# A change to a kernel

A Trainium2 kernel in raw Bass. Each change is traced through the code before it is run; then its result is given, and at the end why.

## The inputs

From the reference program:

~~~python
kernel_name = 'mk_flamingo_gated_d2_seqx_r8_46d15c'
~~~

The reference program's inputs, by name, type and shape:

~~~text
x: float32 [2, 256, 128]
ctx_1024: float32 [2, 512, 128]
mask_1x1xSxS2_bk0: bool [1, 1, 256, 512]
mask_BxSxS2_bk1: bool [2, 256, 512]
g_xattn: float32 [2]
g_ffn: float32 [2]
L0_xattn_Wq: float32 [128, 128]
L0_xattn_bq: float32 [128]
L0_xattn_Wk: float32 [128, 128]
L0_xattn_bk: float32 [128]
L0_xattn_Wv: float32 [128, 128]
L0_xattn_bv: float32 [128]
L0_xattn_Wo: float32 [128, 128]
L0_xattn_bo: float32 [128]
L0_ffn_weight: float32 [128, 128]
L1_xattn_W_Q: float32 [1024, 128]
L1_xattn_b_Q: float32 [1024]
L1_xattn_W_K: float32 [1024, 128]
L1_xattn_b_K: float32 [1024]
L1_xattn_W_V: float32 [1024, 128]
L1_xattn_b_V: float32 [1024]
L1_xattn_W_out: float32 [128, 1024]
L1_xattn_b_out: float32 [128]
L1_ffn_Wg: float32 [128, 32]
L1_ffn_W1: float32 [32, 128, 64]
L1_ffn_W2: float32 [32, 64, 128]
L1_ffn_W3: float32 [32, 128, 64]
L1_ffn_Ws1: float32 [128, 128]
L1_ffn_Ws2: float32 [128, 128]
L1_ffn_Ws3: float32 [128, 128]
~~~

## The kernel

This version passes the check below. Parts that the changes do not touch are left out, as marked.

~~~python
import concourse.bass as bass
from concourse import mybir
from contextlib import ExitStack
F32 = mybir.dt.float32
F32R = mybir.dt.float32r
BF16 = mybir.dt.bfloat16
U8 = mybir.dt.uint8
ALU = mybir.AluOpType
ACT = mybir.ActivationFunctionType
X = mybir.AxisListType.X
P = 128
B, SQ, SK = 2, 256, 512
TOK = B * SQ
NT = TOK // P
NC = B * SK // P
NQ = SQ // P
NK = SK // P
LN_EPS = 1e-5
COL, NCOLS = {}, 0
for _name, _n in (("bq0", 1), ("bk0", 1), ("bq00", 1), ("bk00", 1), ("bq1", 8), ("bk1", 8), ("gates", 4), ("lo_k", 1), ("lo_q", 1),
                  ("neg_half", 4), ("bv0", 1), ("bv1", 8)):
    COL[_name], NCOLS = slice(NCOLS, NCOLS + _n), NCOLS + _n
FAR = 1.7e38
EXPERTS, HID, TOP = 32, 64, 4
CAP = 4 * TOK * TOP // EXPERTS
PAIRS = EXPERTS // 2
HALVES = PAIRS + 1
LEAD = 6
NS, NP, NCOL = 3, 6, 8
NV = 4
NV1 = 3
NKQ = 3
class Block:
    def __init__(self, m, layer, b, g, first):
        self.m, self.layer, self.b, self.g, self.first = m, layer, b, g, first
        self.heads, self.width, self.depth = ((4, 32, 8), (2, 64, 64))[layer]
        self.groups = (4, 8)[layer]
        self.units = self.heads * NQ
        self.end = first + self.units
        last = layer == 1 and b == B - 1 and g == self.groups - 1
        self.mix_at = self.end + (1 if last else (2, 3)[layer])
        late = layer == 1 and b == B - 1 and g >= self.groups - 2
        self.copy_at = self.mix_at + (2 if layer == 1 and not late else 1)
        self.out_at = self.copy_at + (0 if last else 1)
def make_blocks():
    blocks, first = [], 0
    for layer in range(2):
        for b in range(B):
            for g in range((4, 8)[layer]):
                blocks.append(Block(len(blocks), layer, b, g, first))
                first = blocks[-1].end
    return blocks
BLOCKS = make_blocks()
TOTAL = BLOCKS[-1].end
EXPERTS_AT = TOTAL - 1
QUADS = PAIRS // 2
STEPS = QUADS + 1
LN01_AT = 6
L1_AT = BLOCKS[8].first
Y_DONE = {(k.layer, k.b): k.out_at + 1 for k in BLOCKS if k.g == k.groups - 1}
LATE_JOBS = {"ln": 7, "logits": 8, "rank": 14, "turn_gate": 15}
LATE_ROUTER = {3: (0, 1), 5: (3,), 9: (6,), 10: (8, 9, 10), 13: (12,)}
HIDDEN_AT = {e: (e,) for e in range(2 * STEPS)}
HIDDEN_AT.update({STEPS: (), STEPS + 1: (STEPS,), STEPS + 2: (STEPS + 1,), STEPS + 3: (STEPS + 2, STEPS + 3)})
def make_plan():
    before = [("k", 0), ("kn", 0), ("ln", 0, 0), ("q", 0), ("qn", 0)]
    plan = {1: [("v0", 0)]}
    for k in BLOCKS[8:]:
        early = 1 if k.m == 10 else 0
        plan.setdefault(k.first - early - (13 if k.g or k.b else 15), []).append(("k", k.m))
        plan.setdefault(k.first - early - (11 if k.g or k.b else 12), []).append(("q", k.m))
    for n, name in enumerate(("kn", "qn", "v0")):
        plan.setdefault(LN01_AT + 7 + n, []).append((name, 1))
    for two in range(8):
        for half in range(2):
            plan.setdefault(BLOCKS[8 + 2 * two].first - 4 + 4 * half, []).append(("v1", two, half))
    plan.setdefault(18, []).append(("turn_fw",))
    plan.setdefault(LN01_AT + 5, []).append(("ln", 0, 1))
    for k in (BLOCKS[3], BLOCKS[7]):
        plan.setdefault(k.out_at, []).append(("out", k.b))
    for b in range(B):
        for o, job in ((1, ("turn_x", b)), (3, ("rotate", b)), (7, ("turn_xq", b)), (9, ("ffn", b)),
                       (14, ("ln", 2, b))):
            plan.setdefault(Y_DONE[0, b] + o, []).append(job)
    after = {}
    for o, name in ((4, "ln"), (6, "logits"), (12, "rank"), (14, "turn_gate")):
        for b in range(B):
            job = (name, 3, b) if name == "ln" else (name, b)
            if b:
                after.setdefault(LATE_JOBS[name], []).append(job)
            else:
                plan.setdefault(Y_DONE[1, b] + o, []).append(job)
    order = before + [j for t in sorted(plan) for j in plan[t]] + [j for o in sorted(after) for j in after[o]]
    number = {j: n for n, j in enumerate(order)}
    last = [j for o in after for j in after[o]]
    place, count = {}, [0, 0, 0]
    for j in order:
        i = 2 if j == ("logits", 1) else 1 if j in last else number[j] % 2
        place[j] = (i, count[i])
        count[i] += 1
    highs, count = {}, 0
    for j in order:
        if j[0] in ("k", "q", "kn", "qn"):
            count += 1
            highs[j] = count
    after = {o: tuple(js) for o, js in after.items()}
    return before, plan, after, number, place, highs
BEFORE, PLAN, AFTER, NUMBER, PLACE, HIGHS = make_plan()
MORE_ON_ACT = (36, 46, 48, 68, 70, 78, 80, 102, 110, 112)
GATE_SLOTS = 4
RING = 3
LAG = 3
WEIGHTS_AT = dict(zip((88, 90, 92, 94, 96, 98, 106, 107, 109, 110, 112, 113, 115, 116, 118, 119, 122, 123, 124, 125, 126, 127), range(22)))
WEIGHTS_LATER = {0: (22,), 1: (23, 24), 2: (25, 26)}
def on_act(u):
    return u % 2 == 1 or u in MORE_ON_ACT
SPLIT_AT = dict(zip((22, 32, 42, 49, 54, 58, 62, 66, 70, 74, 77, 80),
                    [("ctx", 0), ("ctx", 1)] + [("w1", g) for g in range(8)] + [("ctx", 2), ("ctx", 3)]))
EXPERT_PIECES = (slice(0, 6), slice(6, 12), slice(12, HALVES))
PIECES_FROM = 14
VALUES_AT = {4: (0, (0, 1, 2, 3)), 20: (1, (0,)), 22: (1, (1,)), 29: (1, (2,)), 37: (1, (3,))}
def mixes(k):
    return k.b + 1 if k.layer == 0 else k.m - 5
def turns_of_stack0(m):
    return m // 4 + (1 if m % 4 else 0)
def turns_of_stack(m):
    return (m - 8) // NKQ + 1
def turn_home(u):
    return u % 3 if u < L1_AT else u % 2
def copies_before(i, u):
    return (u - i + 2) // 3
def unit(u):
    k = [k for k in BLOCKS if k.first <= u < k.end][0]
    return (k, *divmod(u - k.first, NQ))
def build(nc, a, out):
    ctx = ExitStack()
    with ctx:
        def sb(name, shape, dt=F32):
            return ctx.enter_context(nc.sbuf_tensor(name, shape, dt))
        def sem(name):
            return ctx.enter_context(nc.semaphore(name))
        bank = [ctx.enter_context(nc.psum_tensor(f"bank{i}", [P, 512], F32)) for i in range(8)]
# ... lines 143 to 146 left out
        job_banks = bank[5:8]
        u_bank, v_bank, moe_bank = (bank[0], bank[2]), (bank[1], bank[3], bank[5]), (bank[4], bank[7])
        ident = sb("ident", [P, P])
        had = sb("had", [P, P])
# ... lines 151 to 155 left out
        neg_half = cols[:, COL["neg_half"]]
        tanh_g = sb("tanh_g", [P, 4])
        warm = sb("warm", [P, 1])
        x_sb = sb("x_sb", [P, NT, P])
        xn = sb("xn", [P, NT, P])
        xnT = sb("xnT", [P, 2, TOK])
        x1_high = sb("x1_high", [P, TOK], F32R)
        x1_low = sb("x1_low", [P, TOK], F32R)
        stats = sb("stats", [P, NT, 6])
        mv = sb("mv", [P, NT, 2])
        veps = sb("veps", [P, NT])
        rstd = sb("rstd", [P, NT])
        tmp = sb("tmp", [P, NQ, P])
        masked = sb("masked", [P, NS, SK])
        probs = sb("probs", [P, NP, SK])
# ... lines 171 to 223 left out
        room = sb("room", [P, NQ])
        sel_b = sb("sel_b", [P, NT, EXPERTS], BF16)
        ex, sc, above, equal, run, sel, kept = (small[:, 64 * i:64 * i + 64].rearrange("p (t e) -> p t e", t=NQ) for i in range(7))
        wgt = small[:, 4 * P - 64:4 * P].rearrange("p (t e) -> p t e", t=NQ)
# ... lines 228 to 231 left out
        def w1_part(n, g):
            return (w1_early if g < 4 else w1_late)[:, g % 4, n, :, :]
        def w1_values(n, g):
            return (w1_early if g < 4 else w1_late)[:, g % 4:g % 4 + 2, n, 2, :]
# ... lines 236 to 240 left out
        hid_high, hid_low = (q1_flat[:, 6 * SQ * i:6 * SQ * (i + 1)].rearrange("p (i t) -> p i t", i=RING) for i in range(2))
        yT = tmp[:, :, :].rearrange("p t c -> p (t c)")
        low_flat = k1_low[:, :, :].rearrange("p i k -> p (i k)")
        query_flat = q1_split[:, :, :, :].rearrange("p i n q -> p (i n q)")
# ... lines 245 to 247 left out
        def expert_step(low, which, d):
            if d < QUADS:
                return homes[3 * d + which][:, 256 * low:256 * low + 256]
            c = 256 * (which % 2) + 128 * low
            return homes[3 * d + which // 2][:, c:c + 128]
        def expert_part(low, which, p):
            d, i = divmod(p, 2)
            return expert_step(low, which, d)[:, i * P:(i + 1) * P]
# ... lines 256 to 268 left out
        scored = sem("scored")
        maxed = sem("maxed")
        exped = sem("exped")
        recipped = sem("recipped")
        normed = sem("normed")
        turned = sem("turned")
        copied = [sem("copied0"), sem("copied1")]
        copied0 = [sem(f"copied0_{i}") for i in range(3)]
        mixed = sem("mixed")
        mix_copied = sem("mix_copied")
        projected_out = sem("projected_out")
        job_done = sem("job_done")
        job_free = [sem("job_free0"), sem("job_free1"), sem("logits_free")]
        half_done = sem("half_done")
        high_ready = sem("high_ready")
        split_step = sem("split_step")
        ctx_split = sem("ctx_split")
        k_staged = [sem("k_staged0"), sem("k_staged1")]
        q_staged = [sem("q_staged0"), sem("q_staged1")]
        stacked0 = [sem(f"stacked0_{i}") for i in range(4)]
        val_ready = sem("val_ready")
        w1_split = sem("w1_split")
        x1_high_ready = sem("x1_high_ready")
        k_stacked = [sem(f"k_stacked{i}") for i in range(NKQ)]
        q_stacked = [sem(f"q_stacked{i}") for i in range(NKQ)]
        q0_ready = sem("q0_ready")
        y_used = sem("y_used")
        bias_scaled = sem("bias_scaled")
        biased = sem("biased")
        xq_ready = sem("xq_ready")
        lmax_ready = sem("lmax_ready")
        sel_ready = sem("sel_ready")
        wgt_ready = sem("wgt_ready")
        gate_staged = sem("gate_staged")
        gate_loaded = [sem(f"gate_loaded{i}") for i in range(GATE_SLOTS)]
        u_ready = sem("u_ready")
        v_ready = sem("v_ready")
        silu_ready = sem("silu_ready")
        prod_ready = sem("prod_ready")
        hid_ready = sem("hid_ready")
        high_hid_ready = sem("high_hid_ready")
        low_hid_ready = sem("low_hid_ready")
        last_low_ready = sem("last_low_ready")
        weights_split = sem("weights_split")
        yT_ready = sem("yT_ready")
        y_turned = sem("y_turned")
        down_done = sem("down_done")
        stored = sem("stored")
        BY_DVE, BY_POOL = ((0, 0), (3, 1)), ((0, 1), (2, 0), (2, 1), (3, 0))
        LN = {(0, 0): 0, (0, 1): 1, (1, 0): 2, (2, 0): 3, (1, 1): 4, (2, 1): 5, (3, 0): 6, (3, 1): 7}
        def ln_tiles(n, b):
            return range(NQ * b, NQ * b + NQ)
        def normed_rows(n, b):
            return (xn_ready, NQ * (BY_DVE.index((n, b)) + 1)) if (n, b) in BY_DVE else (xn_by_pool, NQ * (BY_POOL.index((n, b)) + 1))
        def gated(e):
            return e + 1 - (e + 1) // STEPS
        def jobs_done(groups):
            return 1 + max(n for j, n in NUMBER.items() if (j[0] in ("k", "q") and j[1] - 16 in groups)
                           or (j[0] == "v1" and 2 * j[1] - 8 in groups))
        def freed(job):
            return job_free[PLACE[job][0]], PLACE[job][1] + 1
        staged_k = nc.dram_tensor("staged_k", (B, P, 4, SK), F32R, kind="Internal").ap()
        staged_gate = nc.dram_tensor("staged_gate", (B, PAIRS, 2, SQ), F32, kind="Internal").ap()
        staged_q = nc.dram_tensor("staged_q", (B, P, 4, SQ), F32R, kind="Internal").ap()
        block = ctx.enter_context(nc.Block())
        @block.sync
        def _(sp):
            sp.dma_start(x_sb[:, 0:NQ, :], a["x"][:, 0:NQ, :]).then_inc(ld["x0"], 16)
            sp.dma_start(ctxT[:, 0:SK], a["ctxT"][:, 0:SK]).then_inc(ld["ctx0"], 16)
            sp.dma_start(w0T[:, 0:2, :], a["w0T"][:, 0:2, :]).then_inc(ld["w0"], 16)
            sp.dma_start(fw[:, :], a["L0_ffn_weight"]).then_inc(ld["fw"], 16)
            sp.dma_start(m0_u8[:, :, :], a["mask0"]).then_inc(ld["m0"], 16)
            sp.dma_start(w0T[:, 2:4, :], a["w0T"][:, 2:4, :]).then_inc(ld["w0v"], 16)
            sp.dma_start(x_sb[:, NQ:NT, :], a["x"][:, NQ:NT, :]).then_inc(ld["x1"], 16)
            sp.dma_start(ctxT[:, SK:2 * SK], a["ctxT"][:, SK:2 * SK]).then_inc(ld["ctx1"], 16)
            sp.dma_start(bo0[:, :], a["L0_xattn_bo"].partition_broadcast(P)).then_inc(ld["bo0"], 16)
            sp.dma_start(had[:, :], a["hadamard"]).then_inc(ld["had"], 16)
            def stage_k0(b):
                sp.wait_ge(*freed(("kn", b)))
                for low, src in ((0, k1_high[:, b, :]), (1, k1_low[:, b, :])):
                    sp.dma_start(staged_k[b, :, low::2, :].bitcast(F32),
                                 src.bitcast(F32).unsqueeze(1).to_broadcast([P, 2, SK])).then_inc(k_staged[b], 16)
            def stage_q0(b):
                sp.wait_ge(*freed(("qn", b)))
                for low in range(2):
                    sp.dma_start(staged_q[b, :, 2 * low:2 * low + 2, :].bitcast(F32),
                                 q1_split[:, b, low, :].bitcast(F32).unsqueeze(1).to_broadcast([P, 2, SQ])).then_inc(q_staged[b], 16)
            def stack_k0(k):
                i, c = k.m % 4, 32 * k.g
                sp.wait_ge(k_staged[k.b], 32)
                if k.m >= 4:
                    sp.wait_ge(scored, BLOCKS[k.m - 4].end)
                sp.dma_start(k0[:, i, :].bitcast(F32),
                             staged_k[k.b, c:c + 32, :, :].bitcast(F32).rearrange("c j k -> (c j) k")).then_inc(stacked0[i], 16)
            def stack_q0(k):
                i, c = k.m % 4, 32 * k.g
                sp.wait_ge(q_staged[k.b], 32)
                if k.m >= 4:
                    sp.wait_ge(scored, BLOCKS[k.m - 4].end)
                for h in range(4):
                    sp.dma_start(q0[32 * h:32 * h + 32, i, h, :].bitcast(F32),
                                 staged_q[k.b, c + 8 * h:c + 8 * h + 8, :, :].bitcast(F32)
                                 .rearrange("c j q -> (c j) q")).then_inc(stacked0[i], 16)
# ... lines 372 to 388 left out
            def stack_k(k):
                i, s = k.m % 2, k.m % NKQ
                sp.wait_ge(*freed(("k", k.m)))
                sp.wait_ge(scored, BLOCKS[k.m - NKQ].end)
                for h in range(2):
                    sp.dma_start(k1_both[own[h], s, h, :].bitcast(F32), k1_low[own[h], i, :].bitcast(F32)).then_inc(k_stacked[s], 16)
                    sp.dma_start(k1_both[own[1 - h], s, h, :].bitcast(F32), k1_high[own[h], s, :].bitcast(F32)).then_inc(k_stacked[s], 16)
            def stack_q(k):
                i, s = k.m % 2, k.m % NKQ
                sp.wait_ge(*freed(("q", k.m)))
                sp.wait_ge(scored, BLOCKS[k.m - NKQ].end)
                for h in range(2):
                    sp.dma_start(q1[own[h], s, h, :, :].bitcast(F32),
                                 q1_split[own[h], i, 0, :].bitcast(F32).unsqueeze(1).to_broadcast([64, 2, SQ])).then_inc(q_stacked[s], 16)
                    sp.dma_start(q1_both[own[1 - h], s, h, :].bitcast(F32),
                                 q1_split[own[h], i, 1, :].bitcast(F32)).then_inc(q_stacked[s], 16)
            for t in sorted(PLAN):
                for j in PLAN[t]:
                    if j[0] in ("k", "q") and BLOCKS[j[1]].layer == 1:
                        (stack_k if j[0] == "k" else stack_q)(BLOCKS[j[1]])
                        n = j[1] - PIECES_FROM
                        if j[0] == "q" and 0 <= n < 9:
                            w, name, part = (we1, we3, we2)[n % 3], ("we1", "we3", "we2")[n % 3], EXPERT_PIECES[n // 3]
                            sp.wait_ge(job_done, NUMBER["out", B - 1] + 1)
                            sp.wait_ge(ctx_split, 2 * B)
                            sp.wait_ge(w1_split, 8)
                            sp.wait_ge(mask_ready[1], B * NQ)
                            sp.dma_start(w[:, part, :], a[name][:, part, :]).then_inc(ld[f"moe{n // 3}"], 16)
            def load_gates(b, d):
                n = b * QUADS + d
                if n >= GATE_SLOTS:
                    b_old, d_old = divmod(n - GATE_SLOTS, QUADS)
                    sp.wait_ge(hid_ready, b_old * STEPS + d_old + 1)
                for h in range(2):
                    sp.dma_start(gate_rows[n % GATE_SLOTS][own[h], :].rearrange("p (i t) -> p i t", i=2),
                                 staged_gate[b, 2 * d:2 * d + 2, h, :].partition_broadcast(HID)).then_inc(gate_loaded[n % GATE_SLOTS], 16)
            def store(b):
                sp.wait_ge(y_used, 3 + b)
                sp.dma_start(out.rearrange("b (t p) d -> p b t d", p=P)[:, b, :, :],
                             x_sb[:, NQ * b:NQ * b + NQ, :]).then_inc(stored, 16)
            sp.wait_ge(job_done, jobs_done(range(8)))
            for b in range(B):
                sp.wait_ge(*freed(("turn_gate", b)))
                sp.dma_start(staged_gate[b].rearrange("p h t -> (p h) t"), gateT[b]).then_inc(gate_staged, 16)
                sp.wait_ge(gate_staged, 16 * (b + 1))
                for d in range(QUADS):
                    load_gates(b, d)
            for b in range(B):
                store(b)
            sp.wait_ge(stored, 16 * B)
        @block.gpsimd
        def _(pool):
            late = [0]
            def publish_late(ins):
                late[0] += 1
                ins.then_inc(late_ready, 1)
                pool.wait_ge(late_ready, late[0])
            def rstd_of(n, b):
                pool.wait_ge(var_ready, LN[n, b] + 1)
                ts = ln_tiles(n, b)
                cols = slice(ts[0], ts[-1] + 1)
                pool.tensor_tensor(rstd[:, cols], veps[:, cols], neg_half[:, cols], ALU.pow).then_inc(rstd_ready, 1)
                if (n, b) in BY_POOL:
                    pool.wait_ge(rstd_ready, LN[n, b] + 1)
                    for i in ts:
                        pool.tensor_scalar(xn[:, i, :], x_sb[:, i, :], mv[:, i, 0:1], rstd[:, i:i + 1],
                                           ALU.subtract, ALU.mult).then_inc(xn_by_pool, 1)
            def norm(u):
                pool.wait_ge(recipped, u + 1)
                p = probs[:, u % NP, :]
                pool.tensor_scalar(p, p, rsum[:, u % NCOL:u % NCOL + 1], 1.0, ALU.mult, ALU.mult).then_inc(normed, 1)
            splits = [0]
            def split(high, low, full, ready):
                splits[0] += 1
                pool.tensor_scalar(high, full, 1.0, 1.0, ALU.mult, ALU.mult).then_inc(split_step, 1)
                pool.wait_ge(split_step, splits[0])
                pool.tensor_tensor(low, full, high.bitcast(F32), ALU.subtract).then_inc(ready, 1)
            def split_part(what, n):
                if what == "ctx":
                    if n % 2 == 0:
                        pool.wait_ge(ld[f"ctx{n // 2}"], 16)
                    c = slice(n * SQ, (n + 1) * SQ)
                    split(ctx_high[:, c], ctx_low[:, c], ctxT[:, c], ctx_split)
                else:
                    pool.wait_ge(ld["w1"], 16)
                    if n == 4:
                        pool.wait_ge(scored, TOTAL // 2)
                    split(w1_part(0, n), w1_part(1, n), w1_full[:, n, :, :], w1_split)
# ... lines 477 to 490 left out
            def low_hid(e):
                if e >= 2 * STEPS - 2:
                    return
                cols = 2 * SQ if e % STEPS < QUADS else SQ
                pool.wait_ge(high_hid_ready, e + 1)
                if e >= RING:
                    pool.wait_ge(down_done, e + 1 - RING)
                pool.tensor_tensor(hid_low[:, e % RING, 0:cols], hidT[:, e % RING, 0:cols], hid_high[:, e % RING, 0:cols].bitcast(F32),
                                   ALU.subtract).then_inc(low_hid_ready, 1)
# ... lines 500 to 506 left out
            pool.wait_ge(ld["m0"], 16)
            pool.tensor_scalar(mask0[:, :, :], m0_u8[:, :, :], FAR, -FAR, ALU.mult, ALU.add).then_inc(mask_ready[0], 1)
            pool.wait_ge(fw_ready, 1)
            publish_late(pool.memset(val[:, 1:NV, :, :], 0.0))
            def values(b, g):
                if b:
                    pool.wait_ge(mixed, g + 1)
                pool.wait_ge(*freed(("v0", b)))
                cols_of = [x[:, :, :].rearrange("p k (h j c) -> p k h j c", h=4, j=4)[:, :, :, g, :] for x in (val[:, g, :, :], v_flat)]
                pool.tensor_scalar(cols_of[0], cols_of[1], 1.0, 1.0, ALU.mult, ALU.mult).then_inc(val_ready, 1)
            def scale_bias(layer):
                pool.wait_ge(tanh_ready, 1)
                pool.wait_ge(*((ld["bo1"], 32) if layer else (ld["bo0"], 16)))
                bo = (bo0, bo1)[layer]
                pool.tensor_scalar(bo[:, :], bo[:, :], tanh_g[:, layer:layer + 1], 1.0, ALU.mult, ALU.mult).then_inc(bias_scaled, 1)
            def add_bias(layer, b):
                pool.wait_ge(bias_scaled, layer + 1)
                pool.wait_ge(*normed_rows(2 * layer, b))
                x = x_sb[:, NQ * b:NQ * b + NQ, :]
                pool.tensor_tensor(x, x, (bo0, bo1)[layer][:, :].unsqueeze(1).to_broadcast([P, NQ, P]), ALU.add).then_inc(biased, 1)
            for t in range(-LEAD, TOTAL):
                if 0 <= t + LEAD - 3 < TOTAL:
# ... lines 529 to 555 left out
                if t >= 12 and t % 2 == 0 and t < 12 + 2 * B * NQ:
                    pool.wait_ge(ld["m1"], 16)
                    b, i = divmod((t - 12) // 2, NQ)
                    pool.tensor_scalar(mask1[:, b, i, :], m1_u8[:, b, i, :], -FAR, 0.0, ALU.mult,
                                       ALU.add).then_inc(mask_ready[1], 1)
                if t == TOTAL // 2 + 8:
                    pool.wait_ge(normed, t + LEAD - 2)
# ... lines 563 to 573 left out
        def _(act):
# ... lines 575 to 577 left out
            def exp(u):
                act.wait_ge(maxed, u + 1)
                if u >= NP:
                    act.wait_ge(turned, u - NP + 1)
                if u >= NCOL:
                    act.wait_ge(recipped, u - NCOL + 1)
                c = u % NCOL
                act.activation(probs[:, u % NP, :], masked[:, u % NS, :], ACT.Exp, scale=-1.0,
                               bias=neg_max[:, c:c + 1], accum_out=sums[:, c:c + 1]).then_inc(exped, 1)
            def copy_turned(u):
                k, h, qt = unit(u)
                act.wait_ge(turned, u + 1)
                if k.m >= 2:
                    act.wait_ge(mixed, k.m - 1)
                i = turn_home(u)
                act.activation(probsT[:, k.m % 2, h, :, qt * P:qt * P + P],
                               (turn_bank if k.layer else turn_bank0)[i][:, :].rearrange("p (k q) -> p k q", q=P),
                               ACT.Copy).then_inc((copied if k.layer else copied0)[i], 1)
            def mix_copy(k):
                n = mixes(k)
                act.wait_ge(mixed, k.m + 1)
                if n in (3, 4):
                    act.wait_ge(job_done, NUMBER["out", n - 3] + 1)
                elif n > 4:
                    act.wait_ge(projected_out, n - 4)
                bias = bv1[:, k.g:k.g + 1] if k.layer else bv0[:, 0:1]
                act.activation(mixT[:, n % 2, :], mix_bank[:, 0:SQ], ACT.Identity, bias=bias).then_inc(mix_copied, 1)
            def job(j):
# ... lines 606 to 635 left out
                elif name == "ln":
                    ts = ln_tiles(*j[1:])
                    c = slice(ts[0] * P, (ts[-1] + 1) * P)
                    if j[1] == 2:
                        act.activation(x1_high[:, c], job_bank[:, 0:SQ], ACT.Copy).then_inc(x1_high_ready, 1)
                    elif j[1] == 3:
                        act.activation(xnT[:, 0, c], job_bank[:, 0:SQ], ACT.Copy).then_inc(half_done, 1)
                        act.activation(x1_high[:, c], job_bank[:, 0:SQ], ACT.Copy).then_inc(x1_high_ready, 1)
                    else:
                        act.activation(xnT[:, j[1] % 3, c], job_bank[:, 0:SQ], ACT.Copy).then_inc(free, 1)
                elif name == "turn_x":
                    act.activation(xnT[:, 1, j[1] * SQ:(j[1] + 1) * SQ], job_bank[:, 0:SQ], ACT.Copy).then_inc(free, 1)
                elif name == "turn_fw":
                    act.activation(fwT[:, :], job_bank[:, 0:P], ACT.Copy).then_inc(free, 1)
                elif name == "turn_xq":
                    act.activation(xqT[:, :], job_bank[:, 0:SQ], ACT.Copy).then_inc(free, 1)
                elif name == "logits":
                    act.wait_ge(lmax_ready, j[1] + 1)
# ... lines 654 to 657 left out
                elif name == "turn_gate":
                    act.activation(gateT[j[1]], job_bank[0:EXPERTS, 0:SQ], ACT.Copy).then_inc(free, 1)
            act.wait_ge(warm_ready, 1)
            act.activation(warm[:, :], warm[:, :], ACT.Exp)
            act.wait_ge(ld["cols"], 16)
            for j in BEFORE:
                job(j)
            act.activation(tanh_g[:, :], gates[:, :], ACT.Tanh).then_inc(tanh_ready, 1)
            def attend(t):
                for k in BLOCKS:
                    if t == k.copy_at and (k.layer or k.g == 3):
                        mix_copy(k)
                for j in PLAN.get(t - 1, ()):
                    job(j)
                if 0 <= t + LEAD - 2 < TOTAL:
                    exp(t + LEAD - 2)
                if 0 <= t - 1 < TOTAL and on_act(t - 1):
                    copy_turned(t - 1)
            for t in range(-LEAD, EXPERTS_AT):
                attend(t)
                if t == EXPERTS_AT - 1:
                    act.activation(warm[:, :], warm[:, :], ACT.Silu)
            def high_hid(e):
                cols = 2 * SQ if e % STEPS < QUADS else SQ
                act.wait_ge(hid_ready, e + 1)
                if e >= RING:
                    act.wait_ge(down_done, e + 1 - RING)
                act.activation(hid_high[:, e % RING, 0:cols], hidT[:, e % RING, 0:cols], ACT.Copy).then_inc(high_hid_ready, 1)
            def copy_y(b):
                act.wait_ge(down_done, (b + 1) * STEPS)
                if b:
                    act.wait_ge(y_turned, b)
                act.activation(yT, moe_bank[b][:, 0:SQ], ACT.Copy).then_inc(yT_ready, 1)
            for b in range(B):
                for p in range(HALVES):
                    e, n = b * STEPS + p // 2, b * HALVES + p
                    if b == 0 and p % 2 == 0:
                        attend(EXPERTS_AT + p)
                        attend(EXPERTS_AT + p + 1)
                    for j in AFTER.get(n - 1, ()):
                        if j not in (("ln", 3, 1), ("logits", 1)):
                            job(j)
                    if p % 2 == 0:
                        wide = 2 * SQ if p < PAIRS else SQ
                        act.wait_ge(u_ready, e + 1)
                        if e >= 2:
                            act.wait_ge(hid_ready, e - 1)
                        act.activation(silu[:, e % 2, 0:wide], u_bank[e % 2][:, 0:wide], ACT.Silu).then_inc(silu_ready, 1)
                        if n + 1 == LATE_JOBS["ln"]:
                            job(("ln", 3, 1))
                        if n == LATE_JOBS["logits"]:
                            job(("logits", 1))
                        for done in HIDDEN_AT.get(e - 1, ()):
                            high_hid(done)
                    if n == HALVES + 7:
                        copy_y(0)
            high_hid(2 * STEPS - 1)
            copy_y(1)
        @block.vector
        def _(dve):
            steps = [0]
            def step(ins):
                steps[0] += 1
                ins.then_inc(dve_step, 1)
                dve.wait_ge(dve_step, steps[0])
            def steps_of(instructions):
                for ins in instructions:
                    steps[0] += 1
                    ins.then_inc(dve_step, 1)
                dve.wait_ge(dve_step, steps[0])
            def ln_stats(n, b):
                ts = ln_tiles(n, b)
                steps_of([dve.bn_stats(stats[:, t, :], x_sb[:, t, :]) for t in ts])
                steps_of([dve.bn_aggr(mv[:, t, :], stats[:, t, :]) for t in ts])
                cols = slice(ts[0], ts[-1] + 1)
                dve.tensor_scalar(veps[:, cols], mv[:, cols, 1], LN_EPS, None, ALU.add).then_inc(var_ready, 1)
            def ln_norm(n, b):
                dve.wait_ge(rstd_ready, LN[n, b] + 1)
                for t in ln_tiles(n, b):
                    dve.tensor_scalar(xn[:, t, :], x_sb[:, t, :], mv[:, t, 0:1], rstd[:, t:t + 1],
                                      ALU.subtract, ALU.mult).then_inc(xn_ready, 1)
            def add_y(layer, b, gate):
                x = x_sb[:, NQ * b:NQ * b + NQ, :]
                y = (job_banks[PLACE["out", b][0]][:, 0:SQ] if layer == 0 else moe_bank[0][:, 0:SQ] if layer == 2
                     else y_bank[:, b * SQ:b * SQ + SQ]).rearrange("p (t c) -> p t c", c=P)
                used, n = freed(("out", b)) if layer == 0 else (y_used, 2 * layer + b - 1)
                if layer < 2:
                    dve.wait_ge(biased, (1, 2, 3, 4)[2 * layer + b])
                dve.scalar_tensor_tensor(out=x, in0=y, scalar=tanh_g[:, gate:gate + 1], in1=x,
                                         op0=ALU.mult, op1=ALU.add).then_inc(used, 1)
                dve.wait_ge(used, n)
            def mask_max(u):
                k, h, qt = unit(u)
                dve.wait_ge(scored, u + 1)
                if u >= NS:
                    dve.wait_ge(exped, u - NS + 1)
                mask = mask0[:, qt, :] if k.layer == 0 else mask1[:, k.b, qt, :]
                c = u % NCOL
                dve.tensor_tensor_reduce(out=masked[:, u % NS, :], in0=score_bank[u % 2][:, :], in1=mask,
                                         scale=-float(k.depth) ** -0.5, scalar=3.0e38, op0=ALU.add, op1=ALU.min,
                                         accum_out=neg_max[:, c:c + 1]).then_inc(maxed, 1)
            def recip(u):
                c = u % NCOL
                dve.wait_ge(exped, u + 1)
                if u >= NCOL:
                    dve.wait_ge(normed, u - NCOL + 1)
                dve.reciprocal(rsum[:, c:c + 1], sums[:, c:c + 1]).then_inc(recipped, 1)
            def copy_turned(u):
                k, h, qt = unit(u)
                dve.wait_ge(turned, u + 1)
                if k.m >= 2:
                    dve.wait_ge(mixed, k.m - 1)
                i = turn_home(u)
                dve.tensor_copy(probsT[:, k.m % 2, h, :, qt * P:qt * P + P],
                                (turn_bank if k.layer else turn_bank0)[i][:, :]
                                .rearrange("p (k q) -> p k q", q=P)).then_inc((copied if k.layer else copied0)[i], 1)
            def job(j):
# ... lines 775 to 781 left out
                elif name in ("kn", "qn"):
# ... lines 783 to 787 left out
                    dve.scalar_tensor_tensor(out=low, in0=bank_in, scalar=bias[:, 0:1], in1=high.bitcast(F32),
                                             op0=ALU.add, op1=ALU.subtract).then_inc(free, 1)
                elif name == "v1":
                    two, half = j[1:]
# ... lines 792 to 800 left out
                elif name in ("k", "q"):
                    k = BLOCKS[j[1]]
                    i, row = k.m % 2, slice(k.g, k.g + 1)
                    if k.layer == 0:
                        dve.wait_ge(high_ready, HIGHS[j])
                        if name == "k":
                            dve.scalar_tensor_tensor(out=k0[:, 0, :], in0=job_bank[:, :], scalar=bk00[:, 0:1], in1=high_k.bitcast(F32),
                                                     op0=ALU.add, op1=ALU.add).then_inc(free, 1)
                            return
                        for h in range(2):
# ... lines 811 to 825 left out
                    dve.scalar_tensor_tensor(out=low, in0=bank_in, scalar=bias[:, row], in1=high.bitcast(F32),
                                             op0=ALU.add, op1=ALU.subtract).then_inc(free, 1)
            def query0(h):
                i, r = PLACE["q", 0][0], slice(32 * h, 32 * h + 32)
                ins = dve.scalar_tensor_tensor(out=q0[r, 0, h, :], in0=job_banks[i][r, 0:SQ], scalar=bq00[r, 0:1],
                                               in1=high_q[r, :].bitcast(F32), op0=ALU.add, op1=ALU.add)
                ins.then_inc(q0_ready if h < 3 else job_free[i], 1)
            def quantise(b, part):
# ... lines 834 to 849 left out
                else:
                    steps_of([dve.tensor_scalar(tmp[:, t, :], raw[:, t, :], qs[:, 2, t:t + 1], rounder, ALU.mult, ALU.add)
                              for t in range(NQ)])
                    dve.tensor_scalar(tmp[:, :, :], tmp[:, :, :], rounder + 7.0, -rounder, ALU.min, ALU.add).then_inc(job_free[i], 1)
                    dve.wait_ge(*freed(j))
                    for t in range(NQ):
                        dve.tensor_scalar(xq[:, t, :], tmp[:, t, :], -8.0, qs[:, 1, t:t + 1], ALU.max, ALU.mult).then_inc(xq_ready, 1)
            def ternary(part):
                if part == 0:
# ... lines 859 to 865 left out
                elif part == 2:
                    step(dve.scalar_tensor_tensor(out=fs[:, 0, :], in0=fq[:, :], scalar=0.5, in1=fs[:, 1, :],
                                                  op0=ALU.is_gt, op1=ALU.subtract))
                    dve.tensor_scalar(fq[:, :], fs[:, 0, :], fcol[:, 1:2], None, ALU.mult).then_inc(fw_ready, 1)
            def feed_forward(b, o):
                if o == 0:
# ... lines 872 to 878 left out
                if o == 10:
# ... lines 880 to 884 left out
                    dve.scalar_tensor_tensor(out=x, in0=job_bank[:, 0:SQ].rearrange("p (t c) -> p t c", c=P),
                                             scalar=tanh_g[:, 2:3], in1=x, op0=ALU.mult, op1=ALU.add).then_inc(free, 1)
                    dve.wait_ge(*freed(("ffn", b)))
                    ln_stats(2, b)
            def router(b, o):
# ... lines 890 to 920 left out
                if o == (12 if b else 13):
# ... lines 922 to 926 left out
                    dve.scalar_tensor_tensor(out=kept[:, :, :], in0=rank, scalar=float(CAP), in1=sel[:, :, :],
                                             op0=ALU.is_lt, op1=ALU.mult).then_inc(free, 1)
                    dve.wait_ge(*freed(("rank", b)))
                    dve.tensor_tensor(wgt[:, :, :], kept[:, :, :], sc[:, :, :], ALU.mult).then_inc(wgt_ready, 1)
            dve.wait_ge(ld["x0"], 16)
            ln_stats(0, 0)
            dve.wait_ge(ld["cols"], 16)
            for dst, bias, sign in ((minus_bk0, bk00, lo_k), (minus_bq0, bq00, lo_q)):
                dve.tensor_scalar(dst[:, :], bias[:, :], sign[:, 0:1], None, ALU.mult).then_inc(minus_ready, 1)
            ln_norm(0, 0)
            dve.wait_ge(late_ready, 2)
# ... lines 938 to 965 left out
            def multiply(e):
                if e % STEPS == QUADS:
                    return
                v = v_bank[e % 3][:, :]
                dve.wait_ge(silu_ready, e + 1)
                dve.wait_ge(v_ready, e + 1)
                dve.tensor_tensor(v, v, silu[:, e % 2, :], ALU.mult).then_inc(prod_ready, 1)
            def hidden(e):
                i, n, v = e % RING, gated(e) - 1, v_bank[e % 3]
                if e >= RING:
                    dve.wait_ge(low_hid_ready, e + 1 - RING)
                if e % STEPS == QUADS:
                    dve.wait_ge(silu_ready, e + 1)
                    dve.wait_ge(v_ready, e + 1)
                    dve.tensor_tensor(hidT[:, i, 0:SQ], v[:, 0:SQ], silu[:, e % 2, 0:SQ], ALU.mult).then_inc(hid_ready, 1)
                    return
                dve.wait_ge(prod_ready, n + 1)
                dve.wait_ge(gate_loaded[n % GATE_SLOTS], 32 * (n // GATE_SLOTS + 1))
                dve.tensor_tensor(hidT[:, i, :], v[:, :], gate_rows[n % GATE_SLOTS],
                                  ALU.mult).then_inc(hid_ready, 1)
            for b in range(B):
                for p in range(HALVES):
                    e, n = b * STEPS + p // 2, b * HALVES + p
                    for j in AFTER.get(n, ()) + AFTER.get(n - 1, ()):
                        if (j in AFTER.get(n, ())) == (j == ("ln", 3, 1)):
                            job(j)
                    for o in LATE_ROUTER.get(n, ()):
                        router(1, o)
                    if p % 2 or p == PAIRS:
                        multiply(e)
                        for done in HIDDEN_AT[e]:
                            hidden(done)
                    if b == 0:
                        t = EXPERTS_AT + p
                        if 0 <= t - 1 < TOTAL and not on_act(t - 1):
                            copy_turned(t - 1)
                    if n == HALVES + 9:
                        dve.wait_ge(y_turned, 1)
                        add_y(2, 0, 3)
            for e, cols in ((2 * STEPS - 2, 2 * SQ), (2 * STEPS - 1, SQ)):
                dve.wait_ge(high_hid_ready, e + 1)
                dve.wait_ge(down_done, e + 1 - RING)
                dve.tensor_tensor(hid_low[:, e % RING, 0:cols], hidT[:, e % RING, 0:cols], hid_high[:, e % RING, 0:cols].bitcast(F32),
                                  ALU.subtract).then_inc(last_low_ready, 1)
            dve.wait_ge(y_turned, 2)
            add_y(2, 1, 3)
        @block.tensor
        def _(pe):
            def turn_tiles(dst, tiles, rows=P):
                for t, src in enumerate(tiles):
                    ins = pe.transpose(dst[0:rows, t * P:t * P + P], src, ident[:, :])
                return ins
            def three(dst, high, low, moving_high, moving_low):
                pe.matmul(dst, high, moving_high, start=True, stop=False)
                pe.matmul(dst, high, moving_low, start=False, stop=False)
                return pe.matmul(dst, low, moving_high, start=False, stop=True)
            def job(j):
                name, (i, before) = j[0], PLACE[j]
                job_bank = job_banks[i]
                if before:
                    pe.wait_ge(job_free[i], before)
                if name in ("k", "q"):
                    k = BLOCKS[j[1]]
                    if k.layer == 1:
                        pe.wait_ge(w1_split, k.g + 1)
                        high, low = (w1_part(n, k.g)[:, 0 if name == "q" else 1, :] for n in range(2))
                        if name == "q":
                            pe.wait_ge(*freed(("ln", 2, k.b)))
                            c = slice(k.b * SQ, k.b * SQ + SQ)
                            ins = three(job_bank[:, 0:SQ], high, low, x1_high[:, c], x1_low[:, c])
                        else:
                            pe.wait_ge(ctx_split, 2 * k.b + 2)
                            c = slice(k.b * SK, k.b * SK + SK)
# ... lines 1039 to 1069 left out
                elif name == "ln":
                    pe.wait_ge(*normed_rows(*j[1:]))
                    ins = turn_tiles(job_bank, [xn[:, t, :] for t in ln_tiles(*j[1:])])
                elif name == "out":
                    pe.wait_ge(mix_copied, j[1] + 1)
# ... lines 1075 to 1077 left out
                elif name == "turn_x":
                    pe.wait_ge(*freed(("out", j[1])))
                    ins = turn_tiles(job_bank, [x_sb[:, t, :] for t in ln_tiles(1, j[1])])
                elif name == "rotate":
                    pe.wait_ge(ld["had"], 16)
# ... lines 1083 to 1087 left out
                elif name == "turn_xq":
                    pe.wait_ge(xq_ready, NQ * (j[1] + 1))
                    ins = turn_tiles(job_bank, [xq[:, t, :] for t in range(NQ)])
                elif name == "turn_fw":
                    pe.wait_ge(fw_ready, 1)
# ... lines 1093 to 1098 left out
                elif name == "logits":
                    pe.wait_ge(ld["wg"], 16)
                    pe.wait_ge(half_done, 2 * j[1] + 1)
                    if j[1]:
                        pe.wait_ge(y_used, 2)
                    for t in range(NQ):
                        c = j[1] * SQ + t * P
# ... lines 1106 to 1142 left out
            def turn(u):
                pe.wait_ge(normed, u + 1)
                i = turn_home(u)
                if u < L1_AT:
                    if u >= 3:
                        pe.wait_ge(copied0[i], u // 3)
                elif u < L1_AT + 2:
                    pe.wait_ge(copied0[i], copies_before(i, L1_AT))
                else:
                    pe.wait_ge(copied[i], (u - L1_AT) // 2)
                turn_tiles((turn_bank0 if u < L1_AT else turn_bank)[i], [probs[:, u % NP, n * P:n * P + P] for n in range(NK)]).then_inc(turned, 1)
            def mix(k):
                if k.layer:
# ... lines 1156 to 1178 left out
            def project_out(k):
                n = mixes(k)
                pe.wait_ge(mix_copied, n)
                if k.g == 0:
                    pe.wait_ge(ld["bo1"], 32)
                    if k.b:
                        pe.wait_ge(y_used, 1)
                    else:
                        pe.wait_ge(copied0[2], copies_before(2, L1_AT))
# ... lines 1188 to 1193 left out
            def keep_busy(n):
                for _ in range(n):
                    pe.matmul(mix_bank[:, 0:SQ], val[:, 0, 0, :], val[:, 0, 0:2, :], start=True, stop=True)
# ... lines 1197 to 1203 left out
            def attend(t):
                if 0 <= t + LEAD < TOTAL:
                    scores(t + LEAD)
                for j in PLAN.get(t, ()):
                    job(j)
                for k in BLOCKS:
                    if t == k.mix_at:
                        mix(k)
                    if t == k.out_at and k.layer:
                        project_out(k)
                if 0 <= t < TOTAL:
                    turn(t)
# ... lines 1216 to 1219 left out
            def up(e, which, out, ready):
                b, d = divmod(e, STEPS)
                c = slice(b * SQ, b * SQ + SQ)
                if b == 0:
# ... lines 1224 to 1226 left out
                if which == 1 and e >= 3:
                    pe.wait_ge(hid_ready, e - 2)
                for i, p in enumerate(range(2 * d, min(2 * d + 2, HALVES))):
                    ins = three(out[e % len(out)][:, i * SQ:(i + 1) * SQ], expert_part(0, which, p), expert_part(1, which, p),
                                x1_high[:, c], x1_low[:, c])
                ins.then_inc(ready, 1)
            def down(e):
                b, d = divmod(e, STEPS)
                if e == 0:
                    pe.wait_ge(mix_copied, mixes(BLOCKS[-1]))
                if d == 0 and b:
                    pe.wait_ge(*freed(("logits", 1)))
                if b == 0:
                    pe.wait_ge(weights_split, 3 * d + 3)
                pe.wait_ge(high_hid_ready, e + 1)
                pe.wait_ge(*((low_hid_ready, e + 1) if e < 2 * STEPS - 2 else (last_low_ready, e + 3 - 2 * STEPS)))
                y = moe_bank[b][:, 0:SQ]
                for i, p in enumerate(range(2 * d, min(2 * d + 2, HALVES))):
                    high, low = (hid[:, e % RING, i * SQ:(i + 1) * SQ] for hid in (hid_high, hid_low))
                    w_high, w_low = expert_part(0, 2, p), expert_part(1, 2, p)
                    pe.matmul(y, w_high, high, start=(p == 0), stop=False, skip_group_check=True)
                    pe.matmul(y, w_low, high, start=False, stop=False, skip_group_check=True)
                    ins = pe.matmul(y, w_high, low, start=False, stop=(p == PAIRS), skip_group_check=True)
                ins.then_inc(down_done, 1)
            def turn_y(b):
                pe.wait_ge(yT_ready, b + 1)
                if b:
                    pe.wait_ge(y_used, 3)
                turn_tiles(moe_bank[0], [tmp[:, t, :] for t in range(NQ)]).then_inc(y_turned, 1)
            for b in range(B):
                for p in range(HALVES):
                    e, n = b * STEPS + p // 2, b * HALVES + p
                    if b == 0:
                        attend(EXPERTS_AT + p)
                    if n == 0:
                        pe.wait_ge(maxed, TOTAL)
                        pe.wait_ge(*freed(("ln", 3, 0)))
                    if n == 2:
                        pe.wait_ge(copied[0], (TOTAL - L1_AT) // 2)
                    if n == 3:
                        pe.wait_ge(copied[1], (TOTAL - L1_AT) // 2)
                    if p % 2 == 0:
                        up(e, 0, u_bank, u_ready)
                    if p % 2 or p == PAIRS:
                        up(e, 1, v_bank, v_ready)
                        for done in HIDDEN_AT.get(e - LAG, ()):
                            down(done)
                    if n == HALVES + 9:
                        turn_y(0)
                    for j in AFTER.get(n, ()):
                        if j == ("ln", 3, 1):
                            pe.wait_ge(*freed(("logits", 0)))
                        job(j)
            for e in range(2 * STEPS - LAG, 2 * STEPS):
                for done in HIDDEN_AT[e]:
                    down(done)
            turn_y(1)
def lay_out(inputs, np):
    f = {n: np.asarray(v) for n, v in inputs.items()}
    new = {}
    new["x"] = f["x"].reshape(NT, P, P).transpose(1, 0, 2)
    new["ctxT"] = f["ctx_1024"].reshape(B * SK, P).T
    new["mask0"] = f["mask_1x1xSxS2_bk0"].reshape(NQ, P, SK).transpose(1, 0, 2)
    new["mask1"] = f["mask_BxSxS2_bk1"].reshape(B, NQ, P, SK).transpose(2, 0, 1, 3)
    w00T = np.empty((P, 2, P), np.float32)
    for i, n in enumerate(("L0_xattn_Wq", "L0_xattn_Wk")):
        w00T[:, i, :] = np.repeat(f[n][0:32].T, 4, axis=1)
    new["w00T"] = w00T
# ... lines 1295 to 1300 left out
    w1 = np.empty((P, 8, 3, P), np.float32)
    for i, n in enumerate(("L1_xattn_W_Q", "L1_xattn_W_K", "L1_xattn_W_V")):
        w1[:, :, i, :] = f[n].reshape(8, P, P).transpose(2, 0, 1)
    new["w1"] = w1.reshape(P, 8 * 3 * P)
# ... lines 1305 to 1332 left out
def kernel(**inputs):
# ... lines 1334 to 1339 left out
    def give(name, array):
        arrays[f"in_{name}"] = array
        args[name] = nc.dram_tensor(f"in_{name}", array.shape, _mybir.dt.from_np(array.dtype), kind="ExternalInput").ap()
    for name, array in lay_out(inputs, _np).items():
        give(name, _np.ascontiguousarray(array))
    out = nc.dram_tensor("out_0", (2, 256, 128), _mybir.dt.float32, kind="ExternalOutput").ap()
# ... lines 1346 to 1349 left out
~~~

## The check

Each version is built for the chip and then run in the instruction-level simulator with its race detector on. The run must end, and the outputs must be finite and agree with the reference within bounds. A version can fail by a data race, a semaphore race, a deadlock, NaN or inf, wrong values, a read of memory that it has not written, or a refusal by the build. The simulator fills memory that was never written with NaN and refuses most reads of bytes that still belong to an earlier tile.

## Change 1, to the kernel above

~~~diff
--- before.py
+++ after.py
@@ -106,7 +106,7 @@
     after = {o: tuple(js) for o, js in after.items()}
     return before, plan, after, number, place, highs
 BEFORE, PLAN, AFTER, NUMBER, PLACE, HIGHS = make_plan()
-MORE_ON_ACT = (36, 46, 48, 68, 70, 78, 80, 102, 110, 112)
+MORE_ON_ACT = (6, 36, 40, 42, 46, 48, 68, 70, 78, 80, 102, 110, 112)
 GATE_SLOTS = 4
 RING = 3
 LAG = 3
@@ -293,6 +293,7 @@
         q_stacked = [sem(f"q_stacked{i}") for i in range(NKQ)]
         q0_ready = sem("q0_ready")
         y_used = sem("y_used")
+        y_half = sem("y_half")
         bias_scaled = sem("bias_scaled")
         biased = sem("biased")
         xq_ready = sem("xq_ready")
@@ -424,8 +425,9 @@
                                  staged_gate[b, 2 * d:2 * d + 2, h, :].partition_broadcast(HID)).then_inc(gate_loaded[n % GATE_SLOTS], 16)
             def store(b):
                 sp.wait_ge(y_used, 3 + b)
-                sp.dma_start(out.rearrange("b (t p) d -> p b t d", p=P)[:, b, :, :],
-                             x_sb[:, NQ * b:NQ * b + NQ, :]).then_inc(stored, 16)
+                n = 1 if b else NQ
+                sp.dma_start(out.rearrange("b (t p) d -> p b t d", p=P)[:, b, 0:n, :],
+                             x_sb[:, NQ * b:NQ * b + n, :]).then_inc(stored, 16)
             sp.wait_ge(job_done, jobs_done(range(8)))
             for b in range(B):
                 sp.wait_ge(*freed(("turn_gate", b)))
@@ -435,7 +437,7 @@
                     load_gates(b, d)
             for b in range(B):
                 store(b)
-            sp.wait_ge(stored, 16 * B)
+            sp.wait_ge(stored, 16 * (B + 1))
         @block.gpsimd
         def _(pool):
             late = [0]
@@ -687,7 +689,10 @@
                 act.wait_ge(down_done, (b + 1) * STEPS)
                 if b:
                     act.wait_ge(y_turned, b)
-                act.activation(yT, moe_bank[b][:, 0:SQ], ACT.Copy).then_inc(yT_ready, 1)
+                n = P if b else SQ
+                act.activation(yT[:, 0:n], moe_bank[b][:, 0:n], ACT.Copy).then_inc(yT_ready, 1)
+                if b:
+                    act.activation(yT[:, n:SQ], moe_bank[b][:, n:SQ], ACT.Copy).then_inc(y_half, 1)
             for b in range(B):
                 for p in range(HALVES):
                     e, n = b * STEPS + p // 2, b * HALVES + p
@@ -713,6 +718,8 @@
                         copy_y(0)
             high_hid(2 * STEPS - 1)
             copy_y(1)
+            act.wait_ge(y_used, 5)
+            act.dma_start(out.rearrange("b (t p) d -> p b t d", p=P)[:, 1, 1, :], x_sb[:, NT - 1, :]).then_inc(stored, 16)
         @block.vector
         def _(dve):
             steps = [0]
@@ -1007,8 +1014,11 @@
                 dve.wait_ge(down_done, e + 1 - RING)
                 dve.tensor_tensor(hid_low[:, e % RING, 0:cols], hidT[:, e % RING, 0:cols], hid_high[:, e % RING, 0:cols].bitcast(F32),
                                   ALU.subtract).then_inc(last_low_ready, 1)
-            dve.wait_ge(y_turned, 2)
-            add_y(2, 1, 3)
+            for i, y in enumerate((moe_bank[0], u_bank[0])):
+                dve.wait_ge(y_turned, 2 + i)
+                x = x_sb[:, NQ + i, :]
+                dve.scalar_tensor_tensor(out=x, in0=y[:, 0:P], scalar=tanh_g[:, 3:4], in1=x,
+                                         op0=ALU.mult, op1=ALU.add).then_inc(y_used, 1)
         @block.tensor
         def _(pe):
             def turn_tiles(dst, tiles, rows=P):
@@ -1252,7 +1262,12 @@
                 pe.wait_ge(yT_ready, b + 1)
                 if b:
                     pe.wait_ge(y_used, 3)
-                turn_tiles(moe_bank[0], [tmp[:, t, :] for t in range(NQ)]).then_inc(y_turned, 1)
+                    for i, y in enumerate((moe_bank[0], u_bank[0])):
+                        if i:
+                            pe.wait_ge(y_half, 1)
+                        turn_tiles(y, [tmp[:, i, :]]).then_inc(y_turned, 1)
+                else:
+                    turn_tiles(moe_bank[0], [tmp[:, t, :] for t in range(NQ)]).then_inc(y_turned, 1)
             for b in range(B):
                 for p in range(HALVES):
                     e, n = b * STEPS + p // 2, b * HALVES + p
~~~

### Trace

1. Hunks in order.
- `MORE_ON_ACT` gains 6, 40, 42: those turned-probability copies move from the vector to the scalar engine (turn banks, `probsT`, `copied0`).
- New semaphore `y_half`.
- `store(b)`: for b=1 only tile 0 of `out` and `x_sb`; `stored`.
- Final SP wait becomes `16 * (B + 1)`.
- `copy_y(1)`: two halves of `yT`, incrementing `yT_ready` and `y_half`.
- ACT tail: wait `y_used` 5, then a DMA of `x_sb[:, NT - 1, :]`.
- DVE tail: two adds, from `moe_bank[0]` and `u_bank[0]`, each incrementing `y_used`.
- `turn_y(1)`: two single transposes into `moe_bank[0]` and `u_bank[0]`, each incrementing `y_turned`.

2. Moved copies, semaphore. Layer 0 has 2 x 4 blocks of 4 x 2 = 8 units, so `L1_AT` = 64 and all three units are in layer 0. Homes: 6%3=0, 40%3=1, 42%3=0. Could increments of `copied0[i]` from two engines meet a wait out of turn? `pe.wait_ge(copied0[i], u // 3)` precedes `turn(u)`: turn(6) waits for 2 (units 0 and 3), turn(9) for 3 (0, 3, 6), turn(42) for 14 (0 to 39). Copy u waits `turned >= u + 1`, so the copies of one home follow each other strictly, whichever engine makes them. The same chain orders the ACT read of a turn bank against the next PE write.

3. Moved copies, `probsT`. Both versions of `copy_turned` wait `mixed >= k.m - 1` for k.m >= 2. Unit 6 is block 0, with no wait needed; units 40 and 42 are block 5 and wait for 4, meaning block 3 mixed at t=34. The waits inside `mix` are left out; a count per home as in `copies_before` is indifferent to the engine: for block 0, end 8, home 0 it gives 3, which are units 0, 3, 6.

4. Moved copies, deadlock. ACT at t=7 issues exp(11), then copy 6, needing turn(6). PE reaches turn(6) after scores(12) and the jobs at 6. scores(12) needs the bank of unit 10, so mask_max(10), which waits `exped` 8, that is exp(7), issued by ACT at t=3. turn(6) needs `normed` 7, from exp(6) through `recip` and the pool. None lies behind copy 6. At t=41 the shape is the same: scores(46) is issued at PE t=40 and needs exp(41), issued by ACT at t=37. `rotate` for b=0 sits at 37+3=40 on PE before turn(40), and needs earlier ACT and DVE work. Neither engine can wait for a copy that has not been reached. Lines inside DVE `job` and `quantise` are left out; DVE only loses waits there, so it cannot block more, though ordering gained only through those waits cannot be inspected.

5. Tail counts. `y_used`: `add_y(1, 0)` and `add_y(1, 1)` give 1 and 2, `add_y(2, 0, 3)` gives 3 (2*2+0-1). The two new DVE instructions give 4 and 5. SP store(1) waits 3+1=4, ACT waits 5. `y_turned`: `turn_y(0)` gives 1, `turn_y(1)` gives 2 and 3; DVE waits `2 + i` = 2, 3. `yT_ready`: 1, then 2; `y_half`: 1. `stored`: two SP DMAs and one ACT DMA make 48 = 16*(2+1). The only wait on `stored` asks for the whole total, so an intermediate value from a mixture of DMAs, against which the Trainium skill's DMA page warns, cannot satisfy it.

6. Halves of `yT`. `yT` is `tmp` flattened to 256 columns; half 0 is `tmp[:, 0, :]`, half 1 is `tmp[:, 1, :]`. Does ACT overwrite `tmp` while `turn_y(0)` reads it? `act.wait_ge(y_turned, b)` with b=1 stands before both writes. PE reads half 0 after `yT_ready` 2 and half 1 after `y_half` 1, so each read follows its write, and ACT's second write touches other columns than PE's first read. Both ACT reads come from `moe_bank[1]` = bank 7 after `down_done` 18; PE then writes banks 4 and 0 only, so no PSUM bank is shared at that time.

7. Is bank 0 free for the second transpose? `u_bank[0]` serves even e; the last is e=16 (STEPS=9, e up to 17). Its reader is the ACT Silu raising `silu_ready` to 17. `multiply(16)` waits `silu_ready` 17, `hidden(16)` raises `hid_ready` after that, `high_hid(16)` waits for it, and `down(16)` on PE waits `high_hid_ready` 17. PE is therefore past the Silu read before `turn_y(1)`. e=17 uses bank 2, and the v banks are 1, 3, 5. The group of e=16 was closed by `stop=True` in `three`. No open accumulation remains in bank 0.

8. Bank 4. `pe.wait_ge(y_used, 3)` still precedes the first transpose, so `add_y(2, 0, 3)` has read it. While DVE reads bank 4 after `y_turned` 2, PE may write bank 0; the PSUM page of the Trainium skill makes the collision one of the same bank and quadrant, and these are different banks. The second DVE read of bank 0 waits `y_turned` 3.

9. Values. `tmp[:, i, :]` is [channels, tokens of tile i], transposed into columns 0:128 of the bank; `y[:, 0:P]` is added with `tanh_g[:, 3:4]` to `x_sb[:, NQ + i, :]`, tiles 2 and 3. Old `add_y(2, 1, 3)` had the same gate and no `biased` wait at layer 2. All operands are [128,128] fp32 starting at partition 0, one PSUM tensor input and one in SBUF, in place with equal patterns. `tanh_g` was already read by earlier adds.

10. Stores. SP sends `x_sb[:, 2:3, :]` to tile 0 of b=1 after `y_used` 4; DVE may then be writing tile 3, which SP does not read. ACT sends tile `NT - 1` = 3 to `[:, 1, 1, :]`, shape [128,128], after `y_used` 5, the last possible value. Together with store(0) all four tiles are written once. An ACT-issued plain copy of one dtype is hardware DGE, and legal. The removed DVE wait on `used` had nothing after it, and SP holds the end until 48.

11. One more semaphore: could the 256 on the core, of which some are reserved, be exceeded? The printed names number under about a hundred besides the `ld` set, so there is room. `out` inside ACT is the argument of `build`, as in SP.

12. No fault found. The riskiest new access is the transpose into `u_bank[0]`, closed by `pe.wait_ge(high_hid_ready, e + 1)` in `down(16)` behind `silu_ready` 17. The remaining risk is ordering that hidden DVE lines may have drawn from copies 6, 40 and 42. The forecast is a pass.

Verdict before the run: it passes the check (chance of passing: 88 in 100).

### Result

The version passed the check.

## Why change 1 passed

A near version failed with a data race:

~~~text
PsumBankConflict: PSUM bank conflict (core 0): Activation READ(bank7) and the earlier DVE READ(bank7) both use PSUM bank 7, partitions 0-31, and nothing orders them: the earlier instruction is DVE instruction #654 and engine Activation is only synchronized with DVE instructions through #653.
Prior Instruction I-3471 : DVE TensorCopy wait:S[down_done]>=18 out=[dt.float32@tmp_set+128:[[256, 128], [1, 128]]] in=[dt.float32@bank7_set+128:[[512, 128], [1, 128]]]  update:S[y_half]++1
[cut]
~~~

From that version to this one:

~~~diff
--- before.py
+++ after.py
@@ -107,5 +107,5 @@
     return before, plan, after, number, place, highs
 BEFORE, PLAN, AFTER, NUMBER, PLACE, HIGHS = make_plan()
-MORE_ON_ACT = (36, 46, 48, 68, 70, 78, 80, 102, 110, 112)
+MORE_ON_ACT = (6, 36, 40, 42, 46, 48, 68, 70, 78, 80, 102, 110, 112)
 GATE_SLOTS = 4
 RING = 3
@@ -692,4 +692,6 @@
                 n = P if b else SQ
                 act.activation(yT[:, 0:n], moe_bank[b][:, 0:n], ACT.Copy).then_inc(yT_ready, 1)
+                if b:
+                    act.activation(yT[:, n:SQ], moe_bank[b][:, n:SQ], ACT.Copy).then_inc(y_half, 1)
             for b in range(B):
                 for p in range(HALVES):
@@ -1013,6 +1015,4 @@
                 dve.tensor_tensor(hid_low[:, e % RING, 0:cols], hidT[:, e % RING, 0:cols], hid_high[:, e % RING, 0:cols].bitcast(F32),
                                   ALU.subtract).then_inc(last_low_ready, 1)
-            dve.wait_ge(down_done, 2 * STEPS)
-            dve.tensor_copy(yT[:, P:SQ], moe_bank[1][:, P:SQ]).then_inc(y_half, 1)
             for i, y in enumerate((moe_bank[0], u_bank[0])):
                 dve.wait_ge(y_turned, 2 + i)
~~~

Token tile 1 of batch 1 is now evacuated as its own half, and both halves of `yT` come from `moe_bank[1]`, which is bank 7. The place most easily broken is that second copy. This version puts it on the scalar engine, directly behind the first: `act.activation(yT[:, n:SQ], moe_bank[b][:, n:SQ], ACT.Copy).then_inc(y_half, 1)`. One engine then makes both reads of bank 7, in its strict FIFO order, after `down_done` 18.

The near version made the second copy on the vector engine: `dve.tensor_copy(yT[:, P:SQ], moe_bank[1][:, P:SQ]).then_inc(y_half, 1)`. Both engines were released by the same `down_done` count and nothing ordered them against each other. The message names this pair: Activation READ(bank7) against DVE READ(bank7), I-3471, which waits `down_done` >= 18 and updates `y_half`.

The columns were disjoint and both accesses were reads, yet the rule is by bank and quadrant. The Trainium skill's PSUM page says any two of the three engines collide there, reads against reads included, and the checker applies the same rule.

Afterwards the vector engine reads only banks 4 and 0, each behind its own `y_turned` count, 2 and 3. The second transpose goes into bank 0 while bank 4 is read, so no bank is shared there either. A chip run of this version is not run.

The trace in hindsight. Step 6 decided it: "Both ACT reads come from `moe_bank[1]` = bank 7 after `down_done` 18", with PE afterwards writing only banks 4 and 0. Step 8 carried the same bank rule to the two vector reads, and step 7 correctly freed bank 0 through `silu_ready` 17 and `down(16)`.

Steps 3 and 4 rested partly on `mix`, `scores` and vector job lines that are left out, and step 11 on a rough semaphore count. The pass settles for the simulator the doubt about ordering once drawn from copies 6, 40 and 42, and that the build accepts `y_half`.

To carry over. When the evacuation of one PSUM bank is split into halves, check which engine reads each half: two engines released by the same semaphore count collide on the bank and quadrant even for reads of disjoint columns, whereas two reads on one engine do not.
